# A change to a kernel

A Trainium2 kernel in raw Bass. Each change is traced through the code before it is run; then its result is given, and at the end why.

## The inputs

From the reference program:

~~~python
kernel_name = 'mk_prb_d1_jaxref_r8_42e1d9'
~~~

The reference program's inputs, by name, type and shape:

~~~text
L0_attn_hidden_states: float32 [1, 1024, 512]
L0_attn_in_proj_w: float32 [18560, 512]
L0_attn_conv_w: float32 [10240, 1, 4]
L0_attn_conv_b: float32 [10240]
L0_attn_dt_bias: float32 [128]
L0_attn_A_log: float32 [128]
L0_attn_D: float32 [128]
L0_attn_norm_w: float32 [8192]
L0_attn_out_proj_w: float32 [512, 8192]
L0_ffn_weight: float32 [512, 512]
L0_ffn_bias: float32 [512]
L0_ffn_weight_scale: float32 [512, 16, 1]
L0_ffn_weight_zp: float32 [512, 16, 1]
~~~

## The kernel

This version passes the check below. Parts that the changes do not touch are left out, as marked.

~~~python
from contextlib import ExitStack
import concourse.bass as bass
from concourse import mybir
P = 128
F32 = mybir.dt.float32
F32R = mybir.dt.float32r
ALU = mybir.AluOpType
ACT = mybir.ActivationFunctionType
SEQ, HID = 1024, 512
HEADS, HEAD_DIM = 128, 64
GROUPS, STATE = 8, 128
INNER = HEADS * HEAD_DIM
GROUP_CH = INNER // GROUPS
CONV_DIM = INNER + 2 * GROUPS * STATE
PROJ = INNER + CONV_DIM + HEADS
TAPS = 4
EPS = 1e-5
QUANT_GROUP, QUANT_MAX = 32, 15.0
KT = HID // P
HALF = 512
CH = P
NCH = SEQ // CH
CPB = HALF // CH
PAIRS = INNER // P
PPG = PAIRS // GROUPS
Z0, X0 = 0, PAIRS
B0, C0 = 2 * PAIRS, 2 * PAIRS + GROUPS
DT0 = 2 * PAIRS + 2 * GROUPS
VEC = 66
NEG_ACS, DT, WD, DEC, DCOL, NCOL = 0, 16, 32, 48, 64, 65
# ... lines 31 to 36 stand in the diff
        def sb(name, shape, dt=F32):
            return ctx.enter_context(nc.sbuf_tensor(name, shape, dt))
        def sem(name):
            return ctx.enter_context(nc.semaphore(name))
        xn_hi = sb("xn_hi", [P, KT, SEQ], F32R)
        xn_lo = sb("xn_lo", [P, KT, SEQ], F32R)
# ... lines 43 to 45 left out
        wo_raw = sb("wo_raw", [P, HID])
        wo_hi = sb("wo_hi", [P, PPG * HID], F32R)
        wo_lo = sb("wo_lo", [P, PPG * HID], F32R)
        ys = sb("ys", [P, PPG * SEQ])
        y_hi = [sb(f"y_hi{s}", [P, 4, P], F32R) for s in range(2)]
        y_lo = [sb(f"y_lo{s}", [P, 4, P], F32R) for s in range(2)]
        acc = sb("acc", [P, SEQ // P, HID])
        xT = [sb(f"xT{s}", [P, SEQ]) for s in range(2)]
# ... lines 54 to 56 left out
        g_T = sb("g_T", [P, SEQ])
        vec = [sb(f"vec{s}", [P, VEC]) for s in range(2)]
        cpar = [sb(f"cpar{s}", [P, TAPS + 1]) for s in range(2)]
        acs_row = sb("acs_row", [MR + 4, SEQ], F32R)
        zs = sb("zs", [P, SEQ])
        yoff = sb("yoff", [P, SEQ])
        ysum = sb("ysum", [P, SEQ])
        ysq = sb("ysq", [P, SEQ])
        sqs = sb("sqs", [P, SEQ])
        em = sb("em", [P, 2, SEQ])
# ... lines 67 to 70 left out
        ident = sb("ident", [P, P])
        inv_raw = sb("inv_raw", [P, INV_W])
# ... lines 73 to 78 stand in the diff
        bn_out = sb("bn_out", [P, 8, 2])
        rs = sb("rs", [P, 5, 8])
        dpar = sb("dpar", [P, 2, PAIRS])
        te, tu = (t[:, :, :].rearrange("p c n -> p (c n)") for t in (xs, xw))
        tt = ys[:, 0:PAIRS * VEC]
        xn = ys[:, 0:8 * HID].rearrange("p (i k) -> p i k", i=8)
        ffn_st = [[ys[:, 4224 + (3 * s + j) * HID:4224 + (3 * s + j + 1) * HID] for j in range(3)] for s in range(2)]
        ps = ctx.enter_context(nc.psum_tensor("ps", [P, 8, HALF], F32))
        ps_a, ps_t, ps_n, ps_y = (ps[:, 2 * i:2 * i + 2, :] for i in range(4))
# ... lines 88 to 91 left out
        fa, ft, fn, fy = flat(ps_a), flat(ps_t), flat(ps_n), flat(ps_y)
        acs_d = nc.dram_tensor("acs_parts", [2, HEADS, SEQ], F32, kind="Internal").ap()
        inv_d = nc.dram_tensor("inverse_scales", [HID // QUANT_GROUP, HID], F32, kind="Internal").ap()
# ... lines 95 to 103 left out
        const_ready, mask_step, sel_ready = sem("const_ready"), sem("mask_step"), sem("sel_ready")
        ln_step, ln_root = sem("ln_step"), sem("ln_root")
        xn_turned, xn_hi_ready, xn_lo_ready = sem("xn_turned"), sem("xn_hi_ready"), sem("xn_lo_ready")
# ... lines 107 to 109 left out
        ffn_quant, ffn_round, ffn_deq = sem("ffn_quant"), sem("ffn_round"), sem("ffn_deq")
# ... lines 111 to 115 left out
        tap_first, taps, conv_done = sem("tap_first"), sem("taps"), sem("conv_done")
        b_turned, b_kept, g_done, g_kept = sem("b_turned"), sem("b_kept"), sem("g_done"), sem("g_kept")
        x_turned, xs_ready = sem("x_turned"), sem("xs_ready")
        row_spread, e_ready, ebc_ready = sem("row_spread"), sem("e_ready"), sem("ebc_ready")
        z_ready, states_ready, s_step = sem("z_ready"), sem("states_ready"), sem("s_step")
        m_ready, ydiag, yoff_done = sem("m_ready"), sem("ydiag"), sem("yoff_done")
        yoff_scaled, res_added = sem("yoff_scaled"), sem("res_added")
        y_summed, y_gated, y_squared, sq_added = sem("y_summed"), sem("y_gated"), sem("y_squared"), sem("sq_added")
        sqs_clear = sem("sqs_clear")
        wo_hi_ready, wo_lo_ready = sem("wo_hi_ready"), sem("wo_lo_ready")
# ... lines 126 to 131 stand in the diff
        def conv_no(g, p):
            return g * (PPG + 2) + p + 3
        block = ctx.enter_context(nc.Block())
        @block.sync
        def _(sp):
            x_tiles = x.rearrange("(i p) k -> p i k", p=P)
            for i in range(0, 8, 4):
                sp.dma_start(acc[:, i:i + 4, :], x_tiles[:, i:i + 4, :]).then_inc(x_in, 16)
            def load_w(slot, row, after=None):
                if after is not None:
                    sp.wait_ge(hi_ready[slot], after)
                    sp.wait_ge(lo_ready[slot], after)
                sp.dma_start(w_raw[slot][:, :], w_in[bass.ds(row * P, P), :]).then_inc(raw_in[slot], 16)
            def load_cpar(slot, row, after=None):
                if after is not None:
                    sp.wait_ge(conv_done, after)
                sp.dma_start(cpar[slot][:, :], conv_par[bass.ds(row * P, P), :]).then_inc(cpar_in[slot], 16)
            sp.dma_start(inv_raw[:, :], q_scale.rearrange("g (a o) -> (g a) o", o=INV_W)).then_inc(scale_in, 16)
            load_w(0, DT0)
            load_w(1, X0)
            sp.dma_start(dtb[:, 0:1], dt_bias).then_inc(par_in, 16)
            sp.dma_start(dtb[:, 1:2], a_log).then_inc(par_in, 16)
            for h in range(2):
                sp.dma_start(dpar[h * 64:h * 64 + 64, 0, :], d_pairs[h:h + 1, :].to_broadcast([64, PAIRS])).then_inc(par_in, 16)
            sp.dma_start(dpar[:, 1, :], norm_w).then_inc(par_in, 16)
            load_cpar(0, 0)
            load_cpar(1, PAIRS)
            sp.dma_start(wo_raw[:, :], b_ffn.to_broadcast([P, HID])).then_inc(bias_in, 16)
            sp.wait_ge(inv_ready, 1)
            sp.dma_start(inv_d.rearrange("g (a o) -> (g a) o", o=INV_W), inv_raw[:, :]).then_inc(inv_out, 16)
            sp.wait_ge(inv_out, 16)
            def load_ffn(kt):
                if kt >= 2:
                    sp.wait_ge(ffn_lo, kt - 1)
                w, s, z = ffn_st[kt % 2]
                inv = zs[:, (kt % 2) * HID:(kt % 2 + 1) * HID]
                sp.dma_start(w, w_ffn[kt * P:(kt + 1) * P, :]).then_inc(ffn_in[kt % 2], 16)
                for j in range(P // QUANT_GROUP):
                    r = kt * (P // QUANT_GROUP) + j
                    rows = slice(j * QUANT_GROUP, (j + 1) * QUANT_GROUP)
                    sp.dma_start(s[rows, :], q_scale[r:r + 1, :].to_broadcast([QUANT_GROUP, HID])).then_inc(ffn_in[kt % 2], 16)
                    sp.dma_start(inv[rows, :], inv_d[r:r + 1, :].to_broadcast([QUANT_GROUP, HID])).then_inc(ffn_in[kt % 2], 16)
                    sp.dma_start(z[rows, :], q_zp[r:r + 1, :].to_broadcast([QUANT_GROUP, HID])).then_inc(ffn_in[kt % 2], 16)
# ... lines 175 to 180 left out
            load_cpar(0, PAIRS + GROUPS, 1)
            sp.wait_ge(dt_step, 19)
            sp.dma_start(acs_d[0], wo_hi[:, 4 * HID:6 * HID].bitcast(F32)).then_inc(scratch_out, 16)
            sp.dma_start(acs_d[1], wo_lo[:, 4 * HID:6 * HID].bitcast(F32)).then_inc(scratch_out, 16)
            sp.wait_ge(vec_kept, 6)
            sp.dma_start(vec_d.rearrange("q p v -> p q v"), tt.rearrange("p (q v) -> p q v", v=VEC)).then_inc(scratch_out, 16)
            sp.wait_ge(scratch_out, 48)
            sp.wait_ge(bias_added, 8)
            with sp.Fori(0, GROUPS) as g:
                with sp.Fori(0, PPG // 2) as pp:
                    for par in range(2):
                        q = g * PPG + pp * 2 + par
                        p = pp * 2 + par
# ... lines 194 to 205 stand in the diff
                gn = (g + 1) % GROUPS
                load_w(1, gn + C0, slot_no(g, PPG))
                load_cpar(1, gn + PAIRS, conv_no(g, PPG) - 1)
                load_w(0, gn + B0, slot_no(g, PPG))
                load_cpar(0, gn + PAIRS + GROUPS, conv_no(g, PPG))
            load_w(1, X0, slot_no(GROUPS, 0))
            load_w(0, Z0, slot_no(GROUPS, 0))
            for i in range(8):
                sp.wait_ge(tile_added, 8 * (GROUPS - 1) + i + 1)
                sp.dma_start(out.rearrange("(i p) o -> p i o", p=P)[:, i, :], acc[:, i, :]).then_inc(out_done, 16)
            sp.wait_ge(out_done, 8 * 16)
        @block.gpsimd
        def _(pool):
            eng = nc.gpsimd
# ... lines 220 to 239 stand in the diff
                pool.wait_ge(raw_in[slot], (no + 1) * 16)
                pool.wait_ge(hi_ready[slot], no + 1)
                if not first:
                    pool.wait_ge(proj[slot], no * 2)
                eng.tensor_tensor(w_lo[slot][:, :], w_raw[slot][:, :], w_hi[slot][:, :].bitcast(F32),
                                  ALU.subtract).then_inc(lo_ready[slot], 1)
            split_lo(0, 0, True)
            split_lo(1, 0, True)
            def quantise(kt):
# ... lines 249 to 284 stand in the diff
                        q = g * PPG + pp * 2 + par
# ... lines 286 to 301 stand in the diff
                        ins.then_inc(y_squared, 1)
                        pool.wait_ge(y_squared, q + 1)
                        pool.wait_ge(sqs_clear, g + 1)
                        eng.tensor_tensor(sqs[:, :], sqs[:, :], ysq[:, :], ALU.add).then_inc(sq_added, 1)
                split_lo(0, slot_no(g, PPG) + 1)
                split_lo(1, slot_no(g, PPG) + 1)
        @block.scalar
        def _(act):
            eng = nc.scalar
            def split_hi(slot, no, first=False):
# ... lines 312 to 315 left out
                eng.activation(w_hi[slot][:, :], w_raw[slot][:, :], ACT.Copy).then_inc(hi_ready[slot], 1)
            def first_tap(dst, src, h, cp):
                eng.activation(dst[:, h * HALF:(h + 1) * HALF], src[:, h * HALF:(h + 1) * HALF], ACT.Identity,
                               bias=cp[:, TAPS:TAPS + 1], scale=cp[:, TAPS - 1:TAPS]).then_inc(tap_first, 1)
            def silu(dst, no):
                act.wait_ge(taps, (no + 1) * 6)
                eng.activation(dst[:, :], dst[:, :], ACT.Silu).then_inc(conv_done, 1)
            split_hi(0, 0, True)
# ... lines 324 to 343 stand in the diff
            act.wait_ge(dt_step, 2)
            eng.activation(te, em[:, 1, :], ACT.Exp, scale=-1.0).then_inc(dt_act, 1)
            act.wait_ge(par_in, 80)
            eng.activation(exp_a[:, :], dtb[:, 1:2], ACT.Exp).then_inc(dt_act, 1)
            act.wait_ge(dt_act, 1)
            eng.activation(yoff[:, :], te, ACT.Ln, bias=1.0).then_inc(dt_act, 1)
            act.wait_ge(dt_act, 3)
            eng.activation(ysq[:, :], yoff[:, :], ACT.Exp, scale=-1.0).then_inc(dt_act, 1)
# ... lines 352 to 362 left out
            for c in range(NCH):
                eng.activation(xs[:, c, :], em[:, 1, c * CH:(c + 1) * CH], ACT.Exp, scale=-1.0,
                               bias=em[:, 1, c * CH + CH - 1:c * CH + CH]).then_inc(dt_act, 1)
            eng.activation(dec_end[:, :], em[:, 1, CH - 1::CH], ACT.Exp).then_inc(dt_act, 1)
            round_ffn(2)
# ... lines 368 to 373 left out
            round_ffn(3)
            ffn_high(2)
            ffn_high(3)
            silu(b_T, 1)
            silu(c_T, 2)
# ... lines 379 to 384 stand in the diff
                        q = g * PPG + pp * 2 + par
                        p = pp * 2 + par
# ... lines 387 to 395 stand in the diff
                                                     bias=v[:, NEG_ACS + 2 * c + h:NEG_ACS + 2 * c + h + 1])
                            ins.then_inc(e_ready, 1)
                        def tap(half):
# ... lines 399 to 435 stand in the diff
                    first_tap(c_T, fn, h, cpar[0])
                split_hi(0, slot_no(g, PPG) + 1)
# ... lines 438 to 450 stand in the diff
        @block.vector
        def _(dve):
            eng = nc.vector
            def newton(src, eps, scale, step_sem, root_sem, base, roots):
                def step(ins, k):
                    ins.then_inc(step_sem, 1)
                    dve.wait_ge(step_sem, base + k)
                step(eng.tensor_scalar(rs[:, 0, :], src, scale, eps, ALU.mult, ALU.add), 1)
                step(eng.reciprocal(rs[:, 1, :], rs[:, 0, :]), 2)
                dve.wait_ge(root_sem, roots)
                step(eng.tensor_tensor(rs[:, 3, :], rs[:, 2, :], rs[:, 2, :], ALU.mult), 3)
                step(eng.tensor_tensor(rs[:, 3, :], rs[:, 3, :], rs[:, 0, :], ALU.mult), 4)
                step(eng.tensor_scalar(rs[:, 3, :], rs[:, 3, :], -0.5, 1.5, ALU.mult, ALU.add), 5)
                step(eng.tensor_tensor(rs[:, 4, :], rs[:, 3, :], rs[:, 2, :], ALU.mult), 6)
            def taps_of(dst, src, h, cp, no):
                dve.wait_ge(tap_first, no * 2 + h + 1)
                for k in range(1, TAPS):
                    lo = h * HALF + (k if h == 0 else 0)
                    hi = (h + 1) * HALF
                    eng.scalar_tensor_tensor(out=dst[:, lo:hi], in0=src[:, lo - k:hi - k], scalar=cp[:, TAPS - 1 - k:TAPS - k],
                                             in1=dst[:, lo:hi], op0=ALU.mult, op1=ALU.add).then_inc(taps, 1)
# ... lines 472 to 475 left out
            for i in range(8):
                dve.wait_ge(x_in, 32)
                eng.bn_stats(out=bn_raw[:, i, :], in_=acc[:, i, :]).then_inc(ln_step, 1)
            for i in range(8):
                dve.wait_ge(ln_step, i + 1 if i else 8)
                eng.bn_aggr(out=bn_out[:, i, :], in_=bn_raw[:, i, :]).then_inc(ln_step, 1)
# ... lines 482 to 520 left out
            for c in range(NCH):
                cs = slice(c * CH, (c + 1) * CH)
                eng.tensor_tensor_scan(em[:, 1, cs], ones[:, :], em[:, 0, cs], 0.0, ALU.mult, ALU.add).then_inc(dt_step, 1)
# ... lines 524 to 529 left out
            step(eng.tensor_tensor(tu, te, dt, ALU.mult))
# ... lines 531 to 533 left out
            for kind, scale in ((NEG_ACS, -1.0), (DT, 1.0), (WD, 1.0), (DEC, 1.0)):
                dve.wait_ge(vec_turned, kind // 16 + 1)
                eng.tensor_scalar(t3[:, :, kind:kind + 16].rearrange("p q (c h) -> p q c h", h=2),
                                  ft.rearrange("p (c q h) -> p q c h", c=NCH, h=2), scale, None, ALU.mult).then_inc(vec_kept, 1)
# ... lines 538 to 542 left out
                taps_of(c_T, fa, h, cpar[0], 2)
            for i in range(8):
# ... lines 545 to 563 stand in the diff
                        q = g * PPG + pp * 2 + par
                        p = pp * 2 + par
# ... lines 566 to 572 stand in the diff
                            for dst, kind in ((xs, DT), (xw, WD)):
                                w = v[:, kind + half * CPB * 2:kind + (half + 1) * CPB * 2]
                                ins = eng.tensor_tensor(dst[:, cs, :].rearrange("p c (h d) -> p (c h) d", h=2),
                                                        ps_t[:, half, :].rearrange("p (n d) -> p n d", d=HEAD_DIM),
                                                        w.unsqueeze(2).to_broadcast([P, CPB * 2, HEAD_DIM]), ALU.mult)
                            ins.then_inc(xs_ready, 1)
                        def scores(h):
                            dve.wait_ge(g_kept, g * 2 + 2)
                            dve.wait_ge(e_ready, q * 4 + 2 * h + 2)
                            eng.scalar_tensor_tensor(out=em[:, h, :], in0=em[:, h, :], scalar=1.0, in1=g_T[:, :],
                                                     op0=ALU.min, op1=ALU.mult).then_inc(m_ready, 1)
# ... lines 584 to 591 stand in the diff
                            if c == CPB:
                                dve.wait_ge(states_ready, q * 2 + 2)
                            for h in range(2):
                                hs = slice(h * HEAD_DIM, (h + 1) * HEAD_DIM)
                                dve.wait_ge(s_step, q * 13 + (1 if c == 1 else 2 * (c - 1) + h))
                                eng.scalar_tensor_tensor(out=st[:, c, hs], in0=st[:, c - 1, hs],
# ... lines 598 to 635 stand in the diff
            def project(dst, slot, no, halves=(0, 1), kts=range(KT)):
                if 0 in kts:
                    pe.wait_ge(hi_ready[slot], no + 1)
                    pe.wait_ge(lo_ready[slot], no + 1)
                for h in halves:
                    for kt in kts:
                        for n, (w, a) in enumerate(((w_hi, xn_hi), (w_hi, xn_lo), (w_lo, xn_hi))):
                            ins = eng.matmul(dst[:, h, :], w[slot][:, kt * P:(kt + 1) * P], a[:, kt, h * HALF:(h + 1) * HALF],
# ... lines 644 to 655 stand in the diff
                        c = half * CPB + k
                        ins = eng.matmul(ps_t[:, half, k * P:(k + 1) * P], b_T[:, c * CH:(c + 1) * CH],
                                         c_T[:, c * CH:(c + 1) * CH], start=True, stop=True)
                    ins.then_inc(g_done, 1)
            pe.wait_ge(const_ready, 2)
            for b in range(8):
                half, kt = divmod(b, KT)
                pe.wait_ge(ln_step, 22 + 4 * half + 4)
# ... lines 664 to 671 stand in the diff
            project(ps_a, 1, 1)
            def ffn_tile(i):
# ... lines 674 to 681 left out
                for kt in range(KT):
                    ks = slice(kt * HID, (kt + 1) * HID)
                    for a, w in ((xn_hi, wo_hi), (xn_hi, wo_lo), (xn_lo, wo_hi)):
                        ins = eng.matmul(ffn_ps(i), a[:, kt, i * P:(i + 1) * P], w[:, ks], start=(n == 0), stop=(n == 3 * KT - 1))
                        n += 1
                ins.then_inc(ffn_done, 1)
            pe.wait_ge(dt_step, 19)
            for kind in range(4):
# ... lines 690 to 693 left out
                for c in range(NCH):
                    dst = ft[:, c * P:(c + 1) * P]
                    if kind < 3:
                        src = (em[:, 1, c * CH:(c + 1) * CH], sqs[:, c * CH:(c + 1) * CH], xw[:, c, :])[kind]
                        ins = eng.transpose(dst, src, ident[:, :])
                    else:
                        ins = eng.matmul(dst, dec_end[:, c:c + 1].to_broadcast([P, P]), ident[:, :], start=True, stop=True)
                ins.then_inc(vec_turned, 1)
            for i in range(8):
# ... lines 703 to 711 stand in the diff
                        q = g * PPG + pp * 2 + par
# ... lines 713 to 719 stand in the diff
                            for k in range(CPB):
# ... lines 721 to 727 stand in the diff
                                pe.wait_ge(xs_ready, q * 2 + half + 1)
                            else:
                                pe.wait_ge(e_ready, q * 4 + 2 * (kind - 1) + half + 1)
                            eng.matmul(ps_t[:, half, :], sel[:, kind, :], acs_row[:, half * HALF:(half + 1) * HALF],
                                       start=True, stop=True).then_inc(row_spread, 1)
                        def new_states(chunks):
                            for c in chunks:
                                ins = eng.matmul(fn[:, c * CH:(c + 1) * CH], b_nat[:, c, :], xw[:, c, :], start=True, stop=True)
                            ins.then_inc(states_ready, 1)
                        def scores_x(h):
                            pe.wait_ge(m_ready, q * 2 + h + 1)
                            hs = slice(h * HEAD_DIM, (h + 1) * HEAD_DIM)
                            for c in range(NCH):
                                cs = slice(c * CH, (c + 1) * CH)
                                ins = eng.matmul(fy[hs, cs], xs[:, c, hs], em[:, h, cs], start=True, stop=True)
                            ins.then_inc(ydiag, 1)
                        pe.wait_ge(row_in, (q + 1) * 32)
# ... lines 745 to 759 stand in the diff
                        pe.wait_ge(s_step, q * 13 + 13)
                        for c in range(1, NCH):
                            ins = eng.matmul(fn[:, c * CH:(c + 1) * CH], st[:, c - 1, :], c_T[:, c * CH:(c + 1) * CH],
                                             start=True, stop=True)
# ... lines 764 to 795 stand in the diff
    from concourse import mybir as _mybir
# ... lines 797 to 824 left out
~~~

## The check

Each version is built for the chip and then run in the instruction-level simulator with its race detector on. The run must end, and the outputs must be finite and agree with the reference within bounds. A version can fail by a data race, a semaphore race, a deadlock, NaN or inf, wrong values, a read of memory that it has not written, or a refusal by the build. The simulator fills memory that was never written with NaN and refuses most reads of bytes that still belong to an earlier tile. The race detector takes semaphore waits and drains, with what follows from them, as order. Queue order serves between TensorE's matmuls and transposes, except in the row-tile case below; on another engine it does not order a compute instruction's write after an earlier compute instruction's read, whatever the distance. It also counts as data races, when nothing orders them, two engines on one PSUM bank and 32-partition quadrant, reads included; two matmuls from different row tiles of one tiling mode into one bank and quadrant; and two Pool instructions in which different Q7 cores both read or both write the same 16 partitions, the cores being counted from each operand's start partition. A wait on an engine's compute instruction covers its earlier compute instructions. Most reads of SBUF or PSUM bytes last written under another tensor's name are refused, padding included.

## Change 1, to the kernel above

~~~diff
--- before.py
+++ after.py
@@ -31,6 +31,7 @@
 MR = CH // 2
 FAR = -1e30
 INV_W = HID * HID // QUANT_GROUP // P
+START = 1
 ROUND = 12582912.0
 def mamba_ffn_kernel(nc, x, w_in, conv_par, dt_bias, a_log, d_pairs, norm_w, w_out, w_ffn, b_ffn, q_scale, q_zp, out):
     with ExitStack() as ctx:
@@ -73,6 +74,8 @@
         sel = sb("sel", [MR + 4, 3, P], F32R)
         ones = sb("ones", [P, CH])
         dtb = sb("dtb", [P, 2])
+        quant_bias = sb("quant_bias", [P, 2])
+        warm = sb("warm", [P, 1])
         exp_a = sb("exp_a", [P, 1])
         dec_end = sb("dec_end", [P, NCH])
         bn_raw = sb("bn_raw", [P, 8, 6])
@@ -126,6 +129,7 @@
         sq_done, rs_step, rs_root = sem("sq_done"), sem("rs_step"), sem("rs_root")
         y_hi_ready, y_lo_ready, y_used = sem("y_hi_ready"), sem("y_lo_ready"), sem("y_used")
         tile_added = sem("tile_added")
+        TURN_AT = 4
         HH = SEQ // P * 2
         def slot_no(g, p):
             return g * (PPG + 1) + p + 2
@@ -194,12 +198,12 @@
                         load_w(1, q + X0 + 1, slot_no(g, p))
                         load_w(0, q + Z0, slot_no(g, p))
                         load_cpar((1 + par) % 2, (q + 1), conv_no(g, p) - 1)
-                        sp.wait_ge(res_added, q)
+                        sp.wait_ge(res_added, START + q)
                         sp.dma_start(vec[par][:, :], vec_d.rearrange("q p v -> (q p) v")[bass.ds(q * P, P), :]).then_inc(vec_in[par], 16)
-                        sp.wait_ge(wo_hi_ready, q)
-                        sp.wait_ge(wo_lo_ready, q)
+                        sp.wait_ge(wo_hi_ready, START + q)
+                        sp.wait_ge(wo_lo_ready, START + q)
                         sp.dma_start(wo_raw[:, :], w_out[bass.ds(q * P, P), :]).then_inc(wo_in, 16)
-                        sp.wait_ge(row_spread, q * 6)
+                        sp.wait_ge(row_spread, START + q * 6)
                         for part in range(2):
                             sp.dma_start(acs_row[MR + 2 * part:MR + 2 * part + 2, :].bitcast(F32),
                                          acs_d[part][bass.ds(q * 2, 2), :]).then_inc(row_in, 16)
@@ -220,20 +224,22 @@
             eng.memset(ident[:, :], 0.0).then_inc(mask_step, 1)
             eng.memset(mask[:, :], 1.0).then_inc(mask_step, 1)
             eng.memset(ones[:, :], 1.0).then_inc(mask_step, 1)
-            pool.wait_ge(mask_step, 3)
+            eng.memset(quant_bias[:, 0:1], -ROUND).then_inc(mask_step, 1)
+            eng.memset(quant_bias[:, 1:2], QUANT_MAX).then_inc(mask_step, 1)
+            pool.wait_ge(mask_step, 5)
             eng.affine_select(out=ident[:, :], in_=ident[:, :], compare_op=ALU.not_equal, fill=1.0, base=0,
                               pattern=[[-1, P]], channel_multiplier=1).then_inc(const_ready, 1)
             eng.affine_select(out=mask[:, :], in_=mask[:, :], compare_op=ALU.is_ge, fill=0.0, base=0,
                               pattern=[[1, CH]], channel_multiplier=-1).then_inc(const_ready, 1)
             eng.memset(b_T[0:MR, :], FAR).then_inc(mask_step, 1)
             eng.memset(c_T[0:MR, 0:P], 1.0).then_inc(mask_step, 1)
-            pool.wait_ge(mask_step, 5)
+            pool.wait_ge(mask_step, 7)
             far = b_T[0:MR, :].rearrange("p (c i) -> p c i", c=NCH)
             eng.affine_select(out=far, in_=far, compare_op=ALU.is_ge, fill=0.0, base=-1,
                               pattern=[[0, NCH], [-1, CH]], channel_multiplier=2).then_inc(const_ready, 1)
             eng.affine_select(out=c_T[0:MR, 0:P], in_=c_T[0:MR, 0:P], compare_op=ALU.is_ge, fill=0.0, base=0,
                               pattern=[[1, P]], channel_multiplier=-2).then_inc(mask_step, 1)
-            pool.wait_ge(mask_step, 6)
+            pool.wait_ge(mask_step, 8)
             eng.affine_select(out=c_T[0:MR, 0:P], in_=c_T[0:MR, 0:P], compare_op=ALU.is_ge, fill=0.0, base=1,
                               pattern=[[-1, P]], channel_multiplier=2).then_inc(const_ready, 1)
             def split_lo(slot, no, first=False):
@@ -249,36 +255,44 @@
                 w, s, z = ffn_st[kt % 2]
                 inv = zs[:, (kt % 2) * HID:(kt % 2 + 1) * HID]
                 pool.wait_ge(ffn_in[kt % 2], (kt // 2 + 1) * 13 * 16)
-                for k, ins in enumerate((lambda: eng.tensor_tensor(w, w, inv, ALU.mult), lambda: eng.tensor_tensor(w, w, z, ALU.add),
-                                         lambda: eng.tensor_scalar(w, w, 0.0, QUANT_MAX, ALU.max, ALU.min))):
-                    ins().then_inc(ffn_quant, 1)
-                    pool.wait_ge(ffn_quant, kt * 3 + k + 1)
+                eng.tensor_tensor(w, w, inv, ALU.mult).then_inc(ffn_quant, 1)
+                pool.wait_ge(ffn_quant, kt * 2 + 1)
+                eng.tensor_tensor(w, w, z, ALU.add).then_inc(ffn_quant, 1)
             def dequantise(kt):
                 w, s, z = ffn_st[kt % 2]
-                ks = slice(kt * HID, (kt + 1) * HID)
-                pool.wait_ge(ffn_round, kt * 2 + 2)
+                pool.wait_ge(ffn_round, kt * 4 + 4)
                 eng.tensor_tensor(w, w, z, ALU.subtract).then_inc(ffn_deq, 1)
                 pool.wait_ge(ffn_deq, kt * 2 + 1)
                 eng.tensor_tensor(w, w, s, ALU.mult).then_inc(ffn_deq, 1)
+            def ffn_low(kt):
+                w = ffn_st[kt % 2][0]
+                ks = slice(kt * HID, (kt + 1) * HID)
                 pool.wait_ge(ffn_hi, kt + 1)
                 pool.wait_ge(ffn_deq, kt * 2 + 2)
                 eng.tensor_tensor(wo_lo[:, ks], w, wo_hi[:, ks].bitcast(F32), ALU.subtract).then_inc(ffn_lo, 1)
             quantise(0)
             quantise(1)
             dequantise(0)
+            ffn_low(0)
+            split_lo(0, 1)
             dequantise(1)
-            split_lo(0, 1)
+            ffn_low(1)
             quantise(2)
             split_lo(1, 1)
             quantise(3)
             dequantise(2)
+            ffn_low(2)
             dequantise(3)
+            ffn_low(3)
             pool.wait_ge(ln_step, 30)
             pool.wait_ge(bias_in, 16)
             for i in range(8):
                 eng.tensor_tensor(acc[:, i, :], acc[:, i, :], wo_raw[:, :], ALU.add).then_inc(bias_added, 1)
             split_lo(1, 2)
             split_lo(0, 2)
+            nc.gpsimd.sem_inc(y_summed, START)
+            nc.gpsimd.sem_inc(y_gated, START)
+            nc.gpsimd.sem_inc(sq_added, START)
             with pool.Fori(0, GROUPS) as g:
                 with pool.Fori(0, PPG // 2) as pp:
                     for par in range(2):
@@ -286,16 +300,16 @@
                         p = pp * 2 + par
                         split_lo(1, slot_no(g, p) + 1)
                         split_lo(0, slot_no(g, p) + 1)
-                        pool.wait_ge(y_hi_ready, g * HH)
-                        pool.wait_ge(y_lo_ready, g * HH)
+                        pool.wait_ge(y_hi_ready, START + g * HH)
+                        pool.wait_ge(y_lo_ready, START + g * HH)
                         y = ys[:, bass.ds(p * SEQ, SEQ)]
-                        pool.wait_ge(res_added, q + 2)
+                        pool.wait_ge(res_added, START + q + 2)
                         eng.tensor_tensor(ysum[:, CH:], ysum[:, CH:], yoff[:, CH:], ALU.add).then_inc(y_summed, 1)
-                        pool.wait_ge(y_summed, q + 1)
-                        pool.wait_ge(z_ready, q * 2 + 2)
+                        pool.wait_ge(y_summed, START + q + 1)
+                        pool.wait_ge(z_ready, START + q * 2 + 2)
                         eng.tensor_tensor(y, ysum[:, :], zs[:, :], ALU.mult).then_inc(y_gated, 1)
-                        pool.wait_ge(y_gated, q + 1)
-                        pool.wait_ge(sq_added, q)
+                        pool.wait_ge(y_gated, START + q + 1)
+                        pool.wait_ge(sq_added, START + q)
                         for half in (1, 0):
                             yh = ys[:, bass.ds(p * SEQ + half * HALF, HALF)]
                             ins = eng.tensor_tensor(ysq[:, half * HALF:(half + 1) * HALF], yh, yh, ALU.mult)
@@ -324,20 +338,25 @@
             split_hi(1, 0, True)
             def round_ffn(kt):
                 w = ffn_st[kt % 2][0]
-                act.wait_ge(ffn_quant, kt * 3 + 3)
+                act.wait_ge(ffn_quant, kt * 2 + 2)
                 eng.activation(w, w, ACT.Copy, bias=ROUND).then_inc(ffn_round, 1)
-                act.wait_ge(ffn_round, kt * 2 + 1)
-                eng.activation(w, w, ACT.Copy, bias=-ROUND).then_inc(ffn_round, 1)
+                act.wait_ge(ffn_round, kt * 4 + 1)
+                eng.activation(w, w, ACT.Relu, bias=quant_bias[:, 0:1]).then_inc(ffn_round, 1)
+                act.wait_ge(ffn_round, kt * 4 + 2)
+                eng.activation(w, w, ACT.Relu, bias=quant_bias[:, 1:2], scale=-1.0).then_inc(ffn_round, 1)
+                act.wait_ge(ffn_round, kt * 4 + 3)
+                eng.activation(w, w, ACT.Copy, bias=QUANT_MAX, scale=-1.0).then_inc(ffn_round, 1)
             def ffn_high(kt):
                 act.wait_ge(ffn_deq, kt * 2 + 2)
                 eng.activation(wo_hi[:, kt * HID:(kt + 1) * HID], ffn_st[kt % 2][0], ACT.Copy).then_inc(ffn_hi, 1)
+            act.wait_ge(mask_step, 5)
             act.wait_ge(ln_step, 18)
             eng.activation(rs[:, 2, :], rs[:, 1, :], ACT.Sqrt).then_inc(ln_root, 1)
-            round_ffn(0)
             for b in range(8):
                 half, kt = divmod(b, KT)
                 act.wait_ge(xn_turned, b + 1)
                 eng.activation(xn_hi[:, kt, half * HALF:(half + 1) * HALF], ps[:, b, :], ACT.Copy).then_inc(xn_hi_ready, 1)
+            round_ffn(0)
             round_ffn(1)
             ffn_high(0)
             split_hi(0, 1)
@@ -379,6 +398,10 @@
             split_hi(1, 2)
             split_hi(0, 2)
             act.wait_ge(ffn_done, 8)
+            nc.scalar.sem_inc(ebc_ready, START)
+            nc.scalar.sem_inc(z_ready, START)
+            nc.scalar.sem_inc(y_hi_ready, START)
+            nc.scalar.sem_inc(wo_hi_ready, START)
             with act.Fori(0, GROUPS) as g:
                 with act.Fori(0, PPG // 2) as pp:
                     for par in range(2):
@@ -387,9 +410,9 @@
                         v = vec[par]
                         cp, x_next = cpar[(1 + par) % 2], xT[(par + 1) % 2]
                         act.wait_ge(vec_in[par], (g * (PPG // 2) + pp + 1) * 16)
-                        act.wait_ge(ydiag, q * 2)
+                        act.wait_ge(ydiag, START + q * 2)
                         def decays(h, half):
-                            act.wait_ge(row_spread, q * 6 + 2 * h + half + 1)
+                            act.wait_ge(row_spread, START + q * 6 + 2 * h + half + 1)
                             for k in range(CPB):
                                 c = half * CPB + k
                                 ins = eng.activation(em[:, h, c * CH:(c + 1) * CH], ft[:, c * CH:(c + 1) * CH], ACT.Exp,
@@ -399,37 +422,47 @@
                             act.wait_ge(proj[1], slot_no(g, p) * 2 + half + 1)
                             if half == 0:
                                 act.wait_ge(cpar_in[(1 + par) % 2], (g * 5 + pp + (3 + par) // 2 + 1) * 16)
-                                act.wait_ge(res_added, q + 1)
+                                act.wait_ge(res_added, START + q + 1)
                             first_tap(x_next, fa, half, cp)
                         tap(0)
                         decays(0, 0)
                         decays(0, 1)
+                        decays(1, 0)
                         tap(1)
-                        decays(1, 0)
                         decays(1, 1)
-                        act.wait_ge(y_summed, q)
+                        act.wait_ge(y_summed, START + q)
                         for half in range(2):
-                            act.wait_ge(row_spread, q * 6 + 5 + half)
+                            act.wait_ge(row_spread, START + q * 6 + 5 + half)
                             eng.activation(yoff[:, half * HALF:(half + 1) * HALF], ft[:, half * HALF:(half + 1) * HALF],
                                            ACT.Exp).then_inc(ebc_ready, 1)
                         split_hi(1, slot_no(g, p) + 1)
-                        act.wait_ge(y_used, g * HH)
+                        act.wait_ge(y_used, START + g * HH)
                         act.wait_ge(wo_in, (q + 1) * 16)
                         eng.activation(wo_hi[:, bass.ds(p * HID, HID)], wo_raw[:, :], ACT.Identity,
                                        scale=v[:, NCOL:NCOL + 1]).then_inc(wo_hi_ready, 1)
                         silu(x_next, conv_no(g, p))
-                        act.wait_ge(y_gated, q)
+                        act.wait_ge(y_gated, START + q)
                         for half in range(2):
                             act.wait_ge(proj[0], slot_no(g, p) * 2 + half + 1)
                             eng.activation(zs[:, half * HALF:(half + 1) * HALF], fa[:, half * HALF:(half + 1) * HALF],
                                            ACT.Silu).then_inc(z_ready, 1)
                         split_hi(0, slot_no(g, p) + 1)
+                        eng.activation(warm[:, :], ones[:, 0:1], ACT.Exp)
+                def y_high(j):
+                    i, half = divmod(j, 2)
+                    act.wait_ge(y_gated, START + g * PPG + PPG)
+                    act.wait_ge(y_used, START + g * HH + max(j - 1, 0))
+                    act.wait_ge(y_lo_ready, START + g * HH + max(j - 1, 0))
+                    src = ys[:, half * 4 * SEQ:(half + 1) * 4 * SEQ].rearrange("p (c t) -> p c t", c=4)[:, :, i * P:(i + 1) * P]
+                    eng.activation(y_hi[half][:, :, :], src, ACT.Copy).then_inc(y_hi_ready, 1)
                 act.wait_ge(g_done, g * 2 + 2)
                 act.wait_ge(cpar_in[1], (g * 5 + 6) * 16)
                 for h in range(2):
                     act.wait_ge(proj[0], slot_no(g, PPG) * 2 + h + 1)
                     first_tap(b_T, fa, h, cpar[1])
-                act.wait_ge(yoff_done, g * PPG + PPG)
+                y_high(0)
+                y_high(1)
+                act.wait_ge(yoff_done, START + g * PPG + PPG)
                 act.wait_ge(cpar_in[0], (g * 5 + 7) * 16)
                 for h in range(2):
                     act.wait_ge(proj[1], slot_no(g, PPG) * 2 + h + 1)
@@ -438,13 +471,8 @@
                 split_hi(1, slot_no(g, PPG) + 1)
                 silu(b_T, conv_no(g, PPG))
                 silu(c_T, conv_no(g, PPG) + 1)
-                act.wait_ge(y_gated, g * PPG + PPG)
-                for j in range(HH):
-                    i, half = divmod(j, 2)
-                    act.wait_ge(y_used, g * HH + max(j - 1, 0))
-                    act.wait_ge(y_lo_ready, g * HH + max(j - 1, 0))
-                    src = ys[:, half * 4 * SEQ:(half + 1) * 4 * SEQ].rearrange("p (c t) -> p c t", c=4)[:, :, i * P:(i + 1) * P]
-                    eng.activation(y_hi[half][:, :, :], src, ACT.Copy).then_inc(y_hi_ready, 1)
+                for j in range(2, HH):
+                    y_high(j)
                     if j == 3:
                         act.wait_ge(rs_step, g * 6 + 2)
                         eng.activation(rs[:, 2, :], rs[:, 1, :], ACT.Sqrt).then_inc(rs_root, 1)
@@ -545,19 +573,24 @@
                 dve.wait_ge(ffn_done, i + 1)
                 dve.wait_ge(bias_added, i + 1)
                 eng.tensor_tensor(acc[:, i, :], ffn_ps(i), acc[:, i, :], ALU.add).then_inc(ffn_added, 1)
-            def keep_bg(n):
+            def keep_b(n):
                 for half in range(2):
                     dve.wait_ge(b_turned, n * 2 + half + 1)
                     eng.tensor_copy(b_nat[:, half * CPB:(half + 1) * CPB, :],
                                     ps_t[:, half, :].rearrange("p (c n) -> p c n", c=CPB)).then_inc(b_kept, 1)
+            def keep_g(n):
                 for half in range(2):
                     dve.wait_ge(g_done, n * 2 + half + 1)
                     eng.tensor_tensor(g_T[:, half * HALF:(half + 1) * HALF].rearrange("p (c n) -> p c n", c=CPB),
                                       ps_t[:, half, :].rearrange("p (c n) -> p c n", c=CPB),
                                       mask[:, :].unsqueeze(1).to_broadcast([P, CPB, CH]), ALU.mult).then_inc(g_kept, 1)
-            keep_bg(0)
+            keep_b(0)
+            keep_g(0)
             eng.memset(sqs[:, :], 0.0).then_inc(sqs_clear, 1)
-            eng.memset(bn_raw[:, 0, :], 0.0).then_inc(res_added, 1)
+            nc.vector.sem_inc(yoff_scaled, START)
+            nc.vector.sem_inc(y_lo_ready, START)
+            nc.vector.sem_inc(wo_lo_ready, START)
+            nc.vector.sem_inc(res_added, START + 1)
             with dve.Fori(0, GROUPS) as g:
                 with dve.Fori(0, PPG // 2) as pp:
                     for par in range(2):
@@ -566,7 +599,7 @@
                         v = vec[par]
                         cp, x_next, x_now = cpar[(1 + par) % 2], xT[(par + 1) % 2], xT[par]
                         dve.wait_ge(vec_in[par], (g * (PPG // 2) + pp + 1) * 16)
-                        dve.wait_ge(ydiag, q * 2)
+                        dve.wait_ge(ydiag, START + q * 2)
                         for half in range(2):
                             dve.wait_ge(x_turned, q * 2 + half + 1)
                             cs = slice(half * CPB, (half + 1) * CPB)
@@ -584,8 +617,7 @@
                         taps_of(x_next, fa, 0, cp, conv_no(g, p))
                         scores(0)
                         taps_of(x_next, fa, 1, cp, conv_no(g, p))
-                        scores(1)
-                        dve.wait_ge(yoff_done, q)
+                        dve.wait_ge(yoff_done, START + q)
                         dve.wait_ge(states_ready, q * 2 + 1)
                         eng.tensor_copy(st[:, 0, :], fn[:, 0:CH]).then_inc(s_step, 1)
                         for c in range(1, NCH - 1):
@@ -598,38 +630,47 @@
                                                          scalar=v[:, DEC + 2 * c + h:DEC + 2 * c + h + 1],
                                                          in1=fn[:, c * CH + h * HEAD_DIM:c * CH + (h + 1) * HEAD_DIM],
                                                          op0=ALU.mult, op1=ALU.add).then_inc(s_step, 1)
-                        dve.wait_ge(wo_hi_ready, q + 1)
+                        scores(1)
+                        dve.wait_ge(wo_hi_ready, START + q + 1)
                         ws = bass.ds(p * HID, HID)
                         eng.scalar_tensor_tensor(out=wo_lo[:, ws], in0=wo_raw[:, :], scalar=v[:, NCOL:NCOL + 1],
                                                  in1=wo_hi[:, ws].bitcast(F32), op0=ALU.mult, op1=ALU.subtract).then_inc(wo_lo_ready, 1)
-                        dve.wait_ge(yoff_done, q + 1)
-                        dve.wait_ge(ebc_ready, q * 2 + 2)
+                        dve.wait_ge(yoff_done, START + q + 1)
+                        dve.wait_ge(ebc_ready, START + q * 2 + 2)
                         eng.tensor_tensor(yoff[:, CH:], fn[:, CH:], yoff[:, CH:], ALU.mult).then_inc(yoff_scaled, 1)
-                        dve.wait_ge(ydiag, q * 2 + 2)
-                        dve.wait_ge(y_gated, q)
+                        dve.wait_ge(ydiag, START + q * 2 + 2)
+                        dve.wait_ge(y_gated, START + q)
                         eng.scalar_tensor_tensor(out=ysum[:, :], in0=x_now[:, :], scalar=v[:, DCOL:DCOL + 1], in1=fy,
                                                  op0=ALU.mult, op1=ALU.add).then_inc(res_added, 1)
                 for h in range(2):
                     taps_of(b_T, fa, h, cpar[1], conv_no(g, PPG))
+                def y_low(j):
+                    i, half = divmod(j, 2)
+                    dve.wait_ge(y_gated, START + g * PPG + PPG)
+                    dve.wait_ge(y_hi_ready, START + g * HH + j + 1)
+                    dve.wait_ge(y_used, START + g * HH + max(j - 1, 0))
+                    src = ys[:, half * 4 * SEQ:(half + 1) * 4 * SEQ].rearrange("p (c t) -> p c t", c=4)[:, :, i * P:(i + 1) * P]
+                    eng.tensor_tensor(y_lo[half][:, :, :], src, y_hi[half][:, :, :].bitcast(F32), ALU.subtract).then_inc(y_lo_ready, 1)
+                y_low(0)
+                y_low(1)
                 for h in range(2):
                     taps_of(c_T, fn, h, cpar[0], conv_no(g, PPG) + 1)
-                dve.wait_ge(y_gated, g * PPG + PPG)
-                for j in range(HH):
+                for j in range(2, HH):
                     i, half = divmod(j, 2)
-                    dve.wait_ge(y_hi_ready, g * HH + j + 1)
-                    dve.wait_ge(y_used, g * HH + max(j - 1, 0))
-                    src = ys[:, half * 4 * SEQ:(half + 1) * 4 * SEQ].rearrange("p (c t) -> p c t", c=4)[:, :, i * P:(i + 1) * P]
-                    eng.tensor_tensor(y_lo[half][:, :, :], src, y_hi[half][:, :, :].bitcast(F32), ALU.subtract).then_inc(y_lo_ready, 1)
+                    y_low(j)
                     if j == 3:
                         dve.wait_ge(sq_done, g + 1)
                         newton(ps_y[:, 0, 0:8], EPS, 1.0 / GROUP_CH, rs_step, rs_root, g * 6, g + 1)
                         eng.memset(sqs[:, :], 0.0).then_inc(sqs_clear, 1)
                     if j >= 3 and half == 1:
                         for t in ([6, 7] if j == HH - 1 else [i - 1]):
-                            dve.wait_ge(y_used, g * HH + 2 * t + 2)
+                            dve.wait_ge(y_used, START + g * HH + 2 * t + 2)
                             eng.scalar_tensor_tensor(out=acc[:, t, :], in0=ps_a[:, t % 2, :], scalar=rs[:, 4, t:t + 1],
                                                      in1=acc[:, t, :], op0=ALU.mult, op1=ALU.add).then_inc(tile_added, 1)
-                keep_bg(g + 1)
+                    if j == 2 * TURN_AT + 1:
+                        keep_b(g + 1)
+                    if j == 2 * TURN_AT + 3:
+                        keep_g(g + 1)
         @block.tensor
         def _(pe):
             eng = nc.tensor
@@ -644,12 +685,13 @@
                                              start=(kt == 0 and n == 0), stop=(kt == KT - 1 and n == 2))
                     if KT - 1 in kts:
                         ins.then_inc(proj[slot], 1)
-            def turn_bg(n):
+            def turn_b(n):
                 for half in range(2):
                     for k in range(CPB):
                         c = half * CPB + k
                         ins = eng.transpose(ps_t[:, half, k * P:(k + 1) * P], b_T[:, c * CH:(c + 1) * CH], ident[:, :])
                     ins.then_inc(b_turned, 1)
+            def scores_bc(n):
                 for half in range(2):
                     pe.wait_ge(b_kept, n * 2 + half + 1)
                     for k in range(CPB):
@@ -664,8 +706,10 @@
                 for k in range(4):
                     ins = eng.transpose(ps[:, b, k * P:(k + 1) * P], xn[:, half * 4 + k, kt * P:(kt + 1) * P], ident[:, :])
                 ins.then_inc(xn_turned, 1)
+            pe.wait_ge(xn_lo_ready, 4)
+            project(ps_a, 0, 0, (0,))
             pe.wait_ge(xn_lo_ready, 8)
-            project(ps_a, 0, 0)
+            project(ps_a, 0, 0, (1,))
             project(ps_n, 1, 0)
             project(ps_y, 0, 1)
             pe.wait_ge(dt_step, 1)
@@ -703,9 +747,14 @@
                 ffn_tile(i)
             pe.wait_ge(vec_kept, 4)
             pe.wait_ge(conv_done, 3)
-            turn_bg(0)
+            turn_b(0)
+            scores_bc(0)
             pe.wait_ge(ffn_added, 8)
             pe.wait_ge(sel_ready, 8)
+            nc.tensor.sem_inc(ydiag, START)
+            nc.tensor.sem_inc(yoff_done, START)
+            nc.tensor.sem_inc(y_used, START)
+            nc.tensor.sem_inc(row_spread, START)
             with pe.Fori(0, GROUPS) as g:
                 with pe.Fori(0, PPG // 2) as pp:
                     for par in range(2):
@@ -713,7 +762,7 @@
                         p = pp * 2 + par
                         x_now = xT[par]
                         pe.wait_ge(conv_done, conv_no(g, p))
-                        pe.wait_ge(ebc_ready, q * 2)
+                        pe.wait_ge(ebc_ready, START + q * 2)
                         pe.wait_ge(b_kept, g * 2 + 2)
                         pe.wait_ge(g_kept, g * 2 + 2)
                         for half in range(2):
@@ -721,7 +770,7 @@
                                 c = half * CPB + k
                                 ins = eng.transpose(ps_t[:, half, k * P:(k + 1) * P], x_now[:, c * CH:(c + 1) * CH], ident[:, :])
                             ins.then_inc(x_turned, 1)
-                        pe.wait_ge(z_ready, q * 2)
+                        pe.wait_ge(z_ready, START + q * 2)
                         project(ps_a, 1, slot_no(g, p), (0,))
                         def spread(kind, half):
                             if kind == 0:
@@ -745,15 +794,16 @@
                         spread(0, 0)
                         project(ps_a, 1, slot_no(g, p), (1,), (0,))
                         spread(0, 1)
-                        project(ps_a, 1, slot_no(g, p), (1,), (1, 2, 3))
+                        project(ps_a, 1, slot_no(g, p), (1,), (1, 2))
                         spread(1, 0)
-                        pe.wait_ge(yoff_scaled, q)
+                        project(ps_a, 1, slot_no(g, p), (1,), (3,))
+                        pe.wait_ge(yoff_scaled, START + q)
                         new_states(range(CPB))
                         spread(1, 1)
                         new_states(range(CPB, NCH - 1))
+                        pe.wait_ge(res_added, START + q + 1)
+                        scores_x(0)
                         spread(2, 0)
-                        pe.wait_ge(res_added, q + 1)
-                        scores_x(0)
                         spread(2, 1)
                         pe.wait_ge(taps, conv_no(g, p) * 6 + 6)
                         project(ps_a, 0, slot_no(g, p), (0,))
@@ -764,32 +814,36 @@
                         ins.then_inc(yoff_done, 1)
                         project(ps_a, 0, slot_no(g, p), (1,))
                         scores_x(1)
-                pe.wait_ge(z_ready, (g * PPG + PPG) * 2)
+                pe.wait_ge(z_ready, START + (g * PPG + PPG) * 2)
                 project(ps_a, 0, slot_no(g, PPG))
-                pe.wait_ge(yoff_scaled, g * PPG + PPG)
+                pe.wait_ge(yoff_scaled, START + g * PPG + PPG)
                 project(ps_n, 1, slot_no(g, PPG))
                 pe.wait_ge(taps, conv_no(g, PPG) * 6 + 6)
-                pe.wait_ge(wo_lo_ready, g * PPG + PPG)
+                pe.wait_ge(wo_lo_ready, START + g * PPG + PPG)
                 for i in range(8):
                     if i == 1:
-                        pe.wait_ge(sq_added, g * PPG + PPG)
-                        pe.wait_ge(res_added, g * PPG + PPG + 1)
+                        pe.wait_ge(sq_added, START + g * PPG + PPG)
+                        pe.wait_ge(res_added, START + g * PPG + PPG + 1)
                         for t in range(8):
                             ins = eng.matmul(ps_y[:, 0, t:t + 1], sqs[:, t * P:(t + 1) * P], ones[:, 0:1], start=True, stop=True)
                         ins.then_inc(sq_done, 1)
                     if i >= 2:
                         pe.wait_ge(tile_added, g * 8 + i - 1)
+                    if i == TURN_AT:
+                        pe.wait_ge(conv_done, conv_no(g, PPG) + 2)
+                        pe.wait_ge(ebc_ready, START + (g * PPG + PPG) * 2)
+                        turn_b(g + 1)
+                    if i == TURN_AT + 1:
+                        scores_bc(g + 1)
                     n = 0
                     for half in range(2):
-                        pe.wait_ge(y_lo_ready, g * HH + 2 * i + half + 1)
+                        pe.wait_ge(y_lo_ready, START + g * HH + 2 * i + half + 1)
                         for k in range(4):
                             ws = slice((half * 4 + k) * HID, (half * 4 + k + 1) * HID)
                             for a, w in ((y_hi, wo_hi), (y_hi, wo_lo), (y_lo, wo_hi)):
                                 ins = eng.matmul(ps_a[:, i % 2, :], a[half][:, k, :], w[:, ws], start=(n == 0), stop=(n == 23))
                                 n += 1
                         ins.then_inc(y_used, 1)
-                pe.wait_ge(conv_done, conv_no(g, PPG) + 2)
-                turn_bg(g + 1)
 def kernel(**inputs):
     import numpy as _np
     import concourse.bacc as _bacc
~~~

### Trace

1. Hunks in order.
- Constants: `START = 1`, `TURN_AT = 4`; new SBUF `quant_bias` [P,2] and `warm` [P,1].
- SP loop: waits on `res_added`, `wo_hi_ready`, `wo_lo_ready`, `row_spread` gain `START`.
- Pool prologue: two memsets of `quant_bias`; `mask_step` targets 3,5,6 become 5,7,8.
- Pool `quantise` loses its clamp (`ffn_quant` 3 to 2 per tile); `dequantise` splits off `ffn_low`; `split_lo(0, 1)` moves earlier; Pool does `sem_inc` on three semaphores.
- ACT: `round_ffn` has four steps and moves after the `xn_hi` copies; four `sem_inc`; `decays(1, 0)` goes before `tap(1)`; a `warm` Exp; `y_high(0)` and `y_high(1)` move before the `c_T` taps.
- DVE: `keep_bg` splits; the `bn_raw` memset becomes `sem_inc(res_added, START + 1)`; `scores(1)` moves after the state chain; `y_low(0)` and `y_low(1)` move earlier; the keeps move to j = 9 and 11.
- PE: the first projection splits by half; `turn_b` runs at i = 4 and `scores_bc` at i = 5; `spread` and `scores_x` reorder; four `sem_inc`.

2. Shifted counts. Each biased semaphore has one incrementing engine: Pool for `y_summed`, `y_gated`, `sq_added`; ACT for `ebc_ready`, `z_ready`, `y_hi_ready`, `wo_hi_ready`; DVE for `yoff_scaled`, `y_lo_ready`, `wo_lo_ready`, `res_added`; PE for `ydiag`, `yoff_done`, `y_used`, `row_spread`. `res_added` starts at 2. Pool at q = 0 waits `START + q + 2` = 3, met only by the first residual. At q = 63 it waits 66 = 2 + 64. PE at g = 7 waits 1 + 56 + 8 + 1 = 66. `ydiag` at q = 1 is awaited at 3 = 1 + 2. `s_step`, `m_ready`, `states_ready` and `y_squared` get no bias and their waits none. The counts close.

3. Can the initial increments deadlock? At q = 0 SP waits for value 1 from DVE, ACT and PE. Those increments follow `keep_g(0)`, `ffn_done` 8, and `ffn_added` 8 with `sel_ready` 8. The visible prologue needs SP's prologue loads and, for `split_hi` and `split_lo` with number 2, the two `load_w` at the head of SP's loop, which SP issues ahead of its waits for value 1; SP's loop is entered after `bias_added` 8. No visible cycle.

4. The old memset on `res_added` completed after the earlier DVE work. The Trainium skill's PSUM page states that a sequencer instruction's increment is no completion signal. Does anything at q = 0 lose cover? ACT's `tap(0)` waits value 2, now immediate, then writes `xT[1]`. It also waits `proj[1]`; PE issues that projection after `g_kept` 2, the DVE engine's last prologue instruction but the `sqs` memset. PE's `scores_x(0)` into `fy` waits `m_ready` 1, a real DVE instruction. The memset of `sqs` is awaited through `sqs_clear`. Cover remains.

5. Clamp. After adding ROUND, `Relu(w - ROUND)` gives max(r,0); `Relu(15 - x)` then `15 - x` gives min(x,15). Every in-place step waits: `kt*4 + 1`, `+2`, `+3`, and Pool waits `kt*4 + 4`. For kt = 3 that is 16, the total. `ffn_quant` for kt = 2 waits 5 inside and 6 on ACT. `quant_bias` is written before `mask_step` 5, and `act.wait_ge(mask_step, 5)` precedes any Relu. Immediates and [P,1] pointers are legal biases by the Trainium skill's ScalarE page. Values agree.

6. Pool order: `dequantise(0)`, `ffn_low(0)`, `split_lo(0, 1)`, `dequantise(1)`. `ffn_low(0)` needs `ffn_high(0)`, after `round_ffn(1)`, after `quantise(1)`, which Pool has issued. `split_lo(0, 1)` needs raw load two of slot 0, `hi_ready[0]` 2 and `proj[0]` 2. Could SP's load sit behind `load_ffn(3)`, which waits `ffn_lo` 2? SP's lines there are left out. But ACT's `split_hi(0, 1)` already precedes its `ffn_high(1)`, which the old `dequantise(1)` awaited; so in the passing order that load could not depend on `ffn_lo` 2. No cycle.

7. PE's early half: `xn_lo_ready` 4 precedes writing bank 0 only. The visible ACT order fills b = 0..3, half 0, kt 0..3. The DVE loop producing `xn_lo` is left out; in the same b order its first four cover the operands and bank 0's readers. Bank 1 waits for 8.

8. Pair body. PE: `spread(1, 0)` needs `e_ready` 4q+1, from `decays(0, 0)`; ACT's `decays(1, 0)` needs `row_spread` START+6q+3, from that spread. `tap(1)` then needs half 1's projection, whose last kt follows the spread without another wait. `spread(1, 1)` needs 4q+2; `decays(1, 1)` follows. `scores_x(0)` needs `scores(0)`, which DVE issues before the chain. `spread(2, half)` waits for `decays(1, half)`. The chain needs both `new_states`, ahead of `scores_x(0)`. `scores(1)` is followed by `scores_x(1)`, at PE's end of the pair. No cycle; g_T's next write comes after `g_done`, behind the PE matmul that awaited `scores(1)`.

9. `warm` has no increment. Is its next write ordered? In the next pair ACT's `e_ready` is later than `warm(q)`; `spread(1, 0)` waits for it and ACT waits for `row_spread` before the next `warm`. The repeat write is ordered. `ones` is a finished constant, covered by `mask_step` 5.

10. Group end. PE waits for b's six taps before writing `ps_a`. ACT does b taps, `y_high(0)`, `y_high(1)`, c taps; DVE does b taps, `y_low(0)`, `y_low(1)`, c taps. Each y step waits all eight `y_gated` increments, and buffer reuse waits `y_used` START+16g. Pool needs nothing from the c taps to gate. Both silus follow c taps, before ACT's j = 2.

11. The turn inside the tiles. At i = 4 PE waits `tile_added` 8g+3 (tile 2, DVE j = 7), then both silus, then all `ebc_ready`, so `ps_t` is free. It turns, then uses y 8 and 9. DVE j = 9 needs `y_used` 8, adds tile 3, then does `keep_b`. At i = 5 PE needs `tile_added` 8g+4, just supplied, and `b_kept`. DVE j = 10 and 11 need `y_used` 9 and 10, both from i = 4; tile 4 is added, then `keep_g` waits `g_done` of i = 5. PE's i = 5 matmuls need y 10 and 11, issued before `keep_g`. i = 6 needs tile 4, added. No cycle. `b_nat` is overwritten after `b_turned`, behind PE's last `new_states`; banks 2 and 3 have no other user here, the tile sums using banks 0 and 1.

12. Last group: `turn_b(8)` existed before, and `b_turned`, `b_kept`, `g_done`, `g_kept` still step by two per group. `j = HH - 1` still adds tiles 6 and 7. SBUF growth is 12 bytes before padding; the total cannot be formed with lines left out.

13. No fault was found. The riskiest access is `turn_b(g + 1)` writing `ps_t` between output tiles; `pe.wait_ge(ebc_ready, START + (g * PPG + PPG) * 2)` with `pe.wait_ge(conv_done, conv_no(g, PPG) + 2)` closes it. Residual doubt lies in the hidden prologue lines. The forecast is a pass.

Verdict before the run: it passes the check (chance of passing: 86 in 100).

### Result

The version failed with a data race.

~~~text
PsumBankConflict: PSUM bank conflict (core 0): PE WRITE(ps) and the earlier DVE READ(ps) both use PSUM bank 0, partitions 0-31, and nothing orders them: the earlier instruction is DVE instruction #373 and engine PE is only synchronized with DVE instructions through #372.
Prior Instruction I-1897 : DVE TensorScalarPtr wait:S[y_used]>=R[DVE_tmp_1877] out=[dt.float32@acc_set+3072:[[4096, 128], [1, 512]]] in=[dt.float32@ps_set:[[4096, 128], [1, 512]], dt.float32@rs_set+38:[[40, 128], [1, 1]], dt.float32@acc_set+3072:[[4096, 128], [1, 512]]] op0=AluOpType.mult reverse0=False op1=AluOpType.add reverse1=False apply_transpose=False is_tensor_scalar_addr=False is_scalar_tensor_tensor=True is_tensor_tensor_scan=False negate_second_output=False  update:S[tile_added]++1
Current Instruction I-2271 :  PE Matmult wait:S[lo_ready1]>=R[PE_tmp_2267] out=[dt.float32@ps_set:[[4096, 128], [1, 512]]] in=[dt.float32r@xn_hi_set:[[4096, 128], [1, 512]], dt.float32r@w_hi1_set:[[512, 128], [1, 128]]] start_tensor_calc=True stop_tensor_calc=False tile_size=(128, 128) tile_position=(0, 0) 
~~~

## Trying a fix

The earlier instruction I-1897 is DVE's `tile_added` update: `acc_set+3072` is 6 × 512, so tile 6, and it reads bank 0. I-2271 is PE's matmul on `w_hi1`, the next group's first projection into `ps_a` half 0. PE knows DVE through #372, not #373. Its last tile wait, at i = 7, is `g * 8 + 6`: tiles 0 to 5. Formerly `keep_bg(g + 1)` followed tiles 6 and 7, so the next pair's `b_kept` and `g_kept` waits covered both. The change puts `keep_g(g + 1)` at j = 11, ahead of their adds at j = 15. PE needs count `g * 8 + 8` before reusing either bank. A wait after the tile loop supplies it once per group and keeps the early turn; it also covers tile 7 in bank 1.

~~~diff
--- before.py
+++ after.py
@@ -845,4 +845,5 @@
                                 n += 1
                         ins.then_inc(y_used, 1)
+                pe.wait_ge(tile_added, g * 8 + 8)
 def kernel(**inputs):
     import numpy as _np
~~~

PE now enters the next group only after DVE has added tiles 6 and 7, so both `ps_a` banks are free. The total closes at 8 per group. No cycle arises: those adds wait for `y_used` up to START+16(g+1), all issued by PE before the new wait. No space is added. The remaining risk is a second fault first reached in group 1 or later, or wrong values, both unseen so far; recounted waits there appear closed. Chance of passing: 90 in 100.

The patched version passed the check.

The run confirms the added wait; the patched version was not run on a chip. It cures the fault but asks slightly too much. "PE needs count `g * 8 + 8` before reusing either bank" is false: bank 0 needs `g * 8 + 7`, and bank 1 already follows `xs_ready`, awaited in `spread(0, 0)`. It gives up overlap of the next group's transposes with these adds; a wait for `g * 8` before `project(ps_a, 1, slot_no(g, p), (0,))` would spare them.

## Why change 1 failed

The deciding rule is the check's: two engines on one PSUM bank and quadrant need order. Before the change the order was indirect, through `g_kept`, raised by a later instruction of the same engine. The Trainium skill's PSUM page makes the hazard real on a chip: overlapping accesses raise `PSUM_COLLISION`, and colliding reads mostly return wrong data. Whether these would overlap in time is not run.

The trace in hindsight. Steps 11 and 12 missed it. Step 11 checked the moved keeps only for deadlock, `ps_t` and `b_nat`, and set banks 0 and 1 aside with "the tile sums using banks 0 and 1". Step 12 noted that "`j = HH - 1` still adds tiles 6 and 7" and stopped there. Neither asked what the moved keeps had released besides the banks that they read.

Listing the PE waits between `y_low(15)` and `project(ps_a, 1, slot_no(g, p), (0,))` would have shown no later DVE instruction among them. Step 4 used exactly this indirect cover for the prologue, but it was not reapplied at the group boundary. Step 13's "No fault was found", and its choice of `turn_b(g + 1)` as the riskiest access, are therefore wrong. Its "Residual doubt lies in the hidden prologue lines" pointed away from the fault, whose lines are all printed. The patched version passes with every semaphore number of the trace left as it was.

To carry over. When a signalling instruction moves earlier on its engine, list every access it used to follow and find the wait that now covers each one before the other engine reuses those bytes or that PSUM bank, across the loop boundary too.
